# A change to a kernel

A Trainium2 kernel in raw Bass. Each change is traced through the code before it is run; then its result is given, and at the end why.

## The inputs

From the reference program:

~~~python
kernel_name = 'mk_cond_resid_d1_seqx_r2_3a38c0'
_drawn_inputs = setup_inputs
def setup_inputs(seed: int=0):
    np.random.seed(seed)
    _w = jnp.asarray
    def _rec_inputs():
        import jax
        import jax.numpy as jnp
        _rk = jax.random.key(seed)
        x = -0.0003929 + 0.9999 * jax.random.normal(jax.random.fold_in(_rk, 1), (8, 1024, 512), jnp.float32)
        _lenS = 1024 - jax.random.randint(jax.random.fold_in(_rk, 7), (8,), 0, max(1, 1024 // 4) + 1, jnp.int32)
        _lenS2 = 1024 - jax.random.randint(jax.random.fold_in(_rk, 8), (8,), 0, max(1, 1024 // 4) + 1, jnp.int32)
        itok_BxS_2_50255 = jax.random.randint(jax.random.fold_in(_rk, 11), (8, 1024), 2, 25128, jnp.int32)
        cond_1024 = -0.00920427 + 1.00102 * jax.random.normal(jax.random.fold_in(_rk, 12), (8, 512), jnp.float32)
        return (x, itok_BxS_2_50255, cond_1024)
    x, itok_BxS_2_50255, cond_1024 = _rec_inputs()
    def _L0_cond_setup():
        import jax, jax.numpy as jnp
        import numpy as np
        HASH_PRIME = 5099
        MIN_CAPACITY = 4
        key = jax.random.key(seed)
        ks = jax.random.split(key, 8)
        B, T, D, F, E = (8, 1024, 512, 1024, 16)
        return {'x': jax.random.normal(ks[0], (B, T, D), dtype=jnp.float32), 'token_ids': jax.random.randint(ks[1], (B, T), 0, 50257, dtype=jnp.int32), 'shift_state': jax.random.normal(ks[2], (B, D), dtype=jnp.float32), 'time_maa_k': jax.random.uniform(ks[3], (D,), dtype=jnp.float32), 'time_maa_r': jax.random.uniform(ks[4], (D,), dtype=jnp.float32), 'w_recept': jax.random.normal(ks[5], (D, D), dtype=jnp.float32) * 0.02, 'w_key': jax.random.normal(ks[6], (E, D, F), dtype=jnp.float32) * 0.02, 'w_value': jax.random.normal(ks[7], (E, F, D), dtype=jnp.float32) * 0.02}
    _L0_cond_all = _L0_cond_setup()
    _L0_cond_in = {k: v for k, v in _L0_cond_all.items() if k in ('time_maa_k', 'time_maa_r', 'w_recept', 'w_key', 'w_value')}
    del _L0_cond_all
    return {'x': x, 'itok_BxS_2_50255': itok_BxS_2_50255, 'cond_1024': cond_1024, 'L0_cond_time_maa_k': _L0_cond_in['time_maa_k'], 'L0_cond_time_maa_r': _L0_cond_in['time_maa_r'], 'L0_cond_w_recept': _L0_cond_in['w_recept'], 'L0_cond_w_key': _L0_cond_in['w_key'], 'L0_cond_w_value': _L0_cond_in['w_value']}
def setup_inputs(seed=0):
    import zlib
    import numpy as np
    out = dict(_drawn_inputs(seed))
    spreads = {}
    factors = {'cond_1024': 8.0, 'L0_cond_time_maa_r': 8.0, 'L0_cond_w_recept': 6.101}
    for name, (base, spread) in spreads.items():
        noise = np.random.default_rng([zlib.crc32(name.encode()), seed]).standard_normal(out[name].shape)
        drawn = base * np.exp(spread * noise) if base else spread * noise
        out[name] = jnp.asarray(drawn.astype(out[name].dtype))
    for name, factor in factors.items():
        out[name] = (out[name] * factor).astype(out[name].dtype)
    return out
~~~

## The kernel

This version passes the check below. Parts that the changes do not touch are left out, as marked.

~~~python
import math
from contextlib import ExitStack
import concourse.bass as bass
from concourse import mybir
F32 = mybir.dt.float32
F32R = mybir.dt.float32r
BF16 = mybir.dt.bfloat16
I32 = mybir.dt.int32
ALU = mybir.AluOpType
ACT = mybir.ActivationFunctionType
AX_X = mybir.AxisListType.X
HASH_PRIME = 5099
P = 128
RAW_SLOTS = 3
H_SLOTS = 3
X_SLOTS = 3
BLOCK = 32
MIX_SLOTS = 5
JB = 2
def moe_token_shift(nc, x, pairs, xs_t, ids, maa_k, maa_r, w_recept_t, w_key, w_value, out, gates):
    B, T = ids.shape
    E, D, F = w_key.shape
    N = B * T
    C = N // E
    J = N // P
    ST = C // P
    A = N // P
    G = N // C
    Q = P // BLOCK
    DQ = D // Q
    SB = C // BLOCK
    GB = T // C
    JG = J // JB
    KD, KF = D // P, F // P
    assert E & (E - 1) == 0 and E * C == N and T & (T - 1) == 0 and T % J == 0 and T % C == 0
    assert D == 512 and F == 2 * D and ST == KD == Q == 4 and KF == 8 and G == 16
    assert DQ == KD * BLOCK
    unhash = pow(HASH_PRIME, -1, E)
    CHUNK = F
    FPC = CHUNK // D
    NCH = KD + KF // FPC
    N_CONST = 8
    PE_COUNT, PE_DROP, PE_INVERT, PE_SPREAD = 12, 22, 41, 44
    DVE_ROUTE = (6, 8, 14, 16, 18, 19, 24, 25, 26, 28, 29, 30, 32, 33, 34, 36, 37, 42, 45)
    HALF = C // 2
    WARM = 8
    SIG_AFTER = [g * KD + min(5 + g, 2 * KD - 1) for g in range(G)]
    FIRST_XK = (60, 61, 62, 63)
    FIRST_KEY = (46, 49, 52, 55)
    with ExitStack() as ctx:
        def sb(name, shape, dt):
            return ctx.enter_context(nc.sbuf_tensor(name, shape, dt))
        def psum(name):
            return ctx.enter_context(nc.psum_tensor(name, [P, 512], F32))
        def sem(name):
            return ctx.enter_context(nc.semaphore(name))
        ident = sb("ident", [P, P], F32)
        maar = sb("maar", [P, KD], F32)
        keep_r = sb("keep_r", [P, KD], F32)
        maak = sb("maak", [P, KD], F32)
        sigmoid_table = sb("sigmoid_table", [P, 1], F32)
        mask = sb("mask", [P, A], F32)
        row_tok = sb("row_tok", [P, A], I32)
        row_pair = sb("row_pair", [P, E * SB], I32)
        raw = sb("raw", [P, RAW_SLOTS, CHUNK], F32)
        gate = sb("gate", [P, ST, D], F32)
        phase1_words = []
        with ExitStack() as phase1:
            def p1(name, shape, dt=F32):
                phase1_words.append(math.prod(shape[1:]))
                return phase1.enter_context(nc.sbuf_tensor(name, shape, dt))
# ... lines 72 to 75 left out
            mix = p1("mix", [P, MIX_SLOTS, C])
            xr_hi = p1("xr_hi", [P, 2, KD, C], F32R)
            xr_lo = p1("xr_lo", [P, 2, KD, C], F32R)
        pair_odd = sb("pair_odd", [P, SB, 2 * DQ], F32)
        wv_hi = sb("wv_hi", [P, KF, D], F32R)
        wv_lo = sb("wv_lo", [P, KF, D], F32R)
        hid = sb("hid", [P, H_SLOTS, C], F32)
        h_hi = sb("h_hi", [P, KF, C], F32R)
        h_lo = sb("h_lo", [P, KF, C], F32R)
        sb("phase1_rest", [P, sum(phase1_words) - 4 * KF * C - H_SLOTS * C - SB * 2 * DQ], F32)
        with ExitStack() as routing:
            def rt(name, shape, dt=F32):
                return routing.enter_context(nc.sbuf_tensor(name, shape, dt))
# ... lines 89 to 96 left out
            totals = rt("totals", [P, E], BF16)
            drop_total = rt("drop_total", [P, 1], BF16)
            index_b = rt("index_b", [P, P, JB], BF16)
            index_j = rt("index_j", [P, J], BF16)
            oh_b = rt("oh_b", [P, JG, P, JB], BF16)
            oh_a = rt("oh_a", [P, JG, A, JB], BF16)
            oh_aw = rt("oh_aw", [P, JG, 2, A, JB], BF16)
            b_b = rt("b_b", [P, J], BF16)
            a_b = rt("a_b", [P, J], BF16)
            wide = {name: rt(name, [P, J], dt) for name, dt in (
                ("id_i", I32), ("id_low", I32), ("id_low_b", BF16), ("e_i", I32), ("e_f", F32),
                ("slot_keep", F32), ("within", F32), ("keep", F32), ("drop", F32), ("drop_cum", F32),
                ("drop_rank", F32), ("slot_drop", F32), ("slot_diff", F32), ("slot_i", I32),
# ... lines 110 to 113 left out
            empty = rt("empty", [P, E])
            empty_incl = rt("empty_incl", [P, E])
            empty_excl = rt("empty_excl", [P, E])
            lane = rt("lane", [P, 1])
            slot_pos = rt("slot_pos", [P, ST])
            select = rt("select", [P, Q, Q, BLOCK])
            lane_i = rt("lane_i", [P, 1], I32)
            quarter_i = rt("quarter_i", [P, 1], I32)
            quarter = rt("quarter", [P, 1])
            tok_j = rt("tok_j", [P, A])
            tok_f = rt("tok_f", [P, A])
            zeros = rt("zeros", [P, P + C], BF16)
        id_i = wide["id_i"][:, :]
        wk_hi = sb("wk_hi", [P, KD, F], F32R)
        wk_lo = sb("wk_lo", [P, KD, F], F32R)
        xrow = sb("xrow", [P, ST, D], F32)
        pair_even = sb("pair_even", [P, SB, 2 * DQ], F32)
        prev_t = sb("prev_t", [P, 2, C], F32)
        cur_t = sb("cur_t", [P, 2, C], F32)
        xk_hi = sb("xk_hi", [P, KD, C], F32R)
        xk_lo = sb("xk_lo", [P, KD, C], F32R)
        pair = [pair_even, pair_odd]
        group_gate = [gate, wr_raw]
        acc = [psum(f"acc{i}") for i in range(4)]
        rt_bank = psum("rt_bank")
        count_ps = rt_bank[:, 0:2 * E]
        drop_ps = rt_bank[:, 2 * E:2 * E + 1]
        inv_ps = rt_bank[:, P:P + 2 * A]
        tok_ps = rt_bank[:, 2 * P:2 * P + Q * A]
        s_ids = sem("s_ids")
        s_maak = sem("s_maak")
        s_wrec = [sem(f"s_wrec{k}") for k in range(KD)]
# ... lines 146 to 156 left out
        s_xg = [sem(f"s_xg{b}") for b in range(X_SLOTS)]
        s_store = [sem(f"s_store{b}") for b in range(2)]
        s_cur = [sem(f"s_cur{t}") for t in range(ST)]
        s_pair = [sem(f"s_pair{b}") for b in range(2)]
        s_gat = [sem(f"s_gat{t}") for t in range(ST)]
        s_scat = [sem(f"s_scat{t}") for t in range(ST)]
        s_zero = sem("s_zero")
        s_ident = sem("s_ident")
        s_table = sem("s_table")
        s_const = sem("s_const")
        s_index = sem("s_index")
        s_route = sem("s_route")
        s_totals = sem("s_totals")
        s_drops = sem("s_drops")
        s_count = sem("s_count")
        s_oh = sem("s_oh")
        s_inv = sem("s_inv")
        s_tok = sem("s_tok")
        s_spread = sem("s_spread")
        s_rows = sem("s_rows")
        s_wrhi = sem("s_wrhi")
        s_wrlo = sem("s_wrlo")
        s_hi_right = sem("s_hi_right")
        s_mix = sem("s_mix")
# ... lines 181 to 186 left out
        s_block = sem("s_block")
# ... lines 188 to 201 left out
        def _(sp):
            def load_group(g, k):
                first = g * C + g // GB
                rows = slice(k * P, (k + 1) * P)
                if g == 0 and k == 0:
                    sp.dma_start(xT[:, 0, 0, 1 + HALF:1 + C], xs_t[rows, 1 + HALF:1 + C]).then_inc(
                        s_x[0][0], 16)
                else:
                    sp.dma_start(xT[:, g % X_SLOTS, k, :],
                                 xs_t[rows, first:first + 1 + C]).then_inc(s_x[g % X_SLOTS][k], 16)
            def load_whole_group(g):
                sp.wait_ge(s_mix, KD * (g - X_SLOTS + 1))
                first = g * C + g // GB
                sp.dma_start(xT[:, g % X_SLOTS, :, :],
                             xs_t[:, first:first + 1 + C].rearrange("(k p) n -> p k n", p=P)).then_inc(
                                 s_xg[g % X_SLOTS], 16)
            def store_gates(g):
                sp.wait_ge(s_sig, (g + 1) * ST)
                sp.dma_start(gates[g * C:(g + 1) * C, :].rearrange("(t p) d -> p t d", p=P),
                             group_gate[g % 2][:, :, :]).then_inc(s_store[g % 2], 16)
            key = w_key.rearrange("e (k p) f -> e k p f", p=P)
            value = w_value.rearrange("e (c i p) d -> e c p i d", p=P, i=FPC)
            def load_weight(n):
                e, c = divmod(n, NCH)
                if n >= RAW_SLOTS:
                    sp.wait_ge(s_wlo, n - RAW_SLOTS + 1)
                slot = raw[:, n % RAW_SLOTS, :]
                if c < KD:
                    sp.dma_start(slot, key[e, c]).then_inc(s_raw[n % RAW_SLOTS], 16)
                else:
                    sp.dma_start(slot.rearrange("p (i d) -> p i d", i=FPC),
                                 value[e, c - KD]).then_inc(s_raw[n % RAW_SLOTS], 16)
            def load_w_recept(k):
                sp.dma_start(wr_raw[:, k, :], w_recept_t[k * P:(k + 1) * P, :]).then_inc(s_wrec[k], 16)
            sp.dma_start(xT[:, 0, 0, 0:1 + HALF], xs_t[0:P, 0:1 + HALF]).then_inc(s_x_left, 16)
            load_w_recept(0)
            load_group(0, 0)
            for k in range(1, KD):
                load_group(0, k)
                load_w_recept(k)
            for k in range(KD):
                load_group(1, k)
            sp.dma_start(id_i, ids.rearrange("b (q j) -> (b q) j", j=J)).then_inc(s_ids, 16)
            sp.dma_start(maak[:, :], maa_k[:, :]).then_inc(s_maak, 16)
            for k in range(KD):
                load_group(2, k)
            for g in range(G):
                if g == 3:
                    for n in range(RAW_SLOTS):
                        load_weight(n)
                if g + X_SLOTS < G:
                    load_whole_group(g + X_SLOTS)
                for c in range(KD):
                    if FIRST_KEY[c] // KD == g:
                        load_weight(RAW_SLOTS + c)
                store_gates(g)
            for n in range(RAW_SLOTS + KD, E * NCH):
                load_weight(n)
        @block.gpsimd
        def _(pool):
            small_ints = {"allow_small_or_imprecise_dtypes": True}
            pool.memset(ident[:, :], 0.0).then_inc(s_zero, 1)
            pool.wait_ge(s_zero, 1)
            pool.affine_select(out=ident[:, :], in_=ident[:, :], compare_op=ALU.not_equal, fill=1.0,
                               base=0, pattern=[[-1, P]], channel_multiplier=1).then_inc(s_ident, 1)
            pool.iota(residue[:, :], [[unhash, E]], base=0, channel_multiplier=0).then_inc(s_table, 1)
            pool.wait_ge(s_maar, 16)
            pool.tensor_scalar(keep_r[:, :], maar[:, :], -1.0, 1.0, ALU.mult, ALU.add).then_inc(s_keep, 1)
            pool.wait_ge(s_mix_left, 1)
            pool.tensor_copy(xr_hi[:, 0, 0, 0:HALF], mix[:, 0, 0:HALF]).then_inc(s_hi_left, 1)
            pool.wait_ge(s_mix, 1)
            pool.tensor_copy(xr_hi[:, 0, 0, HALF:C], mix[:, 0, HALF:C]).then_inc(s_hi_right, 1)
            pool.memset(segment[:, :, :], 1.0).then_inc(s_zero, 1)
            pool.wait_ge(s_zero, 2)
            pool.memset(segment[:, :, 0:1], 0.0).then_inc(s_table, 1)
            pool.memset(tri[:, :], 1.0).then_inc(s_zero, 1)
            pool.memset(ones[:, :], 1.0).then_inc(s_const, 1)
            pool.wait_ge(s_zero, 3)
            pool.affine_select(out=tri[:, :], in_=tri[:, :], compare_op=ALU.is_gt, fill=0.0,
                               base=0, pattern=[[1, P]], channel_multiplier=-1).then_inc(s_const, 1)
            pool.iota(slot_base[:, :], [[C, E]], base=-1, channel_multiplier=0,
                      **small_ints).then_inc(s_const, 1)
            pool.memset(wide["ones_j"][:, :], 1.0).then_inc(s_const, 1)
            pool.iota(lane[:, :], [[0, 1]], base=0, channel_multiplier=1,
                      **small_ints).then_inc(s_const, 1)
            pool.iota(lane_i[:, :], [[0, 1]], base=0, channel_multiplier=1).then_inc(s_const, 1)
            pool.iota(slot_pos[:, :], [[P, ST]], base=0, channel_multiplier=1,
                      **small_ints).then_inc(s_const, 1)
            pool.iota(index_j[:, :], [[1, J]], base=0, channel_multiplier=0,
                      **small_ints).then_inc(s_const, 1)
            pool.iota(index_b[:, :, :], [[1, P], [0, JB]], base=0, channel_multiplier=0,
                      **small_ints).then_inc(s_index, 1)
            def gather(table, e, t, rows, dst, s):
                a = e * ST + t
                pool.indirect_dma_start(dst, None, table,
                                        bass.IndirectOffsetOnAxis(rows[:, a:a + 1], 0)).then_inc(s, 16)
            def gather_cur(e, t):
                if e > 0:
                    pool.wait_ge(s_scat[t], 16 * e)
                gather(x, e, t, row_tok, xrow[:, t, :], s_cur[t])
            def gather_gate(e, t):
                if e > 0:
                    pool.wait_ge(s_res, (e - 1) * ST + t + 1)
                gather(gates, e, t, row_tok, gate[:, t, :], s_gat[t])
            def gather_pairs(e):
                if e >= 2:
                    pool.wait_ge(s_block, 2 * KD * (e - 1))
                for i in range(SB):
                    a = e * SB + i
                    pool.indirect_dma_start(pair[e % 2][:, i, :], None, pairs,
                                            bass.IndirectOffsetOnAxis(row_pair[:, a:a + 1], 0)).then_inc(
                                                s_pair[e % 2], 16)
            def scatter(e, t):
                a = e * ST + t
                pool.wait_ge(s_res, e * ST + t + 1)
                pool.indirect_dma_start(out, bass.IndirectOffsetOnAxis(row_tok[:, a:a + 1], 0),
                                        xrow[:, t, :], None).then_inc(s_scat[t], 16)
            pool.wait_ge(s_rows, 1)
            gather_pairs(0)
            for t in range(ST):
                gather_cur(0, t)
            pool.wait_ge(s_mix, G * KD)
            gather_pairs(1)
            for b in range(2):
                pool.wait_ge(s_store[b], 16 * (G // 2))
            for t in range(ST):
                gather_gate(0, t)
            for e in range(E):
                if e + 2 < E:
                    gather_pairs(e + 2)
                for t in range(ST):
                    scatter(e, t)
                    if e + 1 < E:
# ... lines 335 to 343 left out
        def weight_dst(n, key, value):
            c = n % NCH
            return key[:, c, :] if c < KD else value[:, (c - KD) * FPC:(c - KD + 1) * FPC, :].rearrange(
                "p i d -> p (i d)")
        @block.scalar
        def _(act):
# ... lines 350 to 362 left out
            def split_xr(n):
                g, k = divmod(n, KD)
                act.wait_ge(s_mix, n + 1)
                if g >= 2:
                    act.wait_ge(s_R, ST * (g - 1))
                act.copy(xr_hi[:, g % 2, k, :], mix[:, n % MIX_SLOTS, :]).then_inc(s_rhi, 1)
            def sigmoids(g):
                for t in range(ST):
                    act.wait_ge(s_R, g * ST + t + 1)
                    if g == 1 and t == 0:
                        act.wait_ge(s_wrlo, KD)
                    if g > 1:
                        act.wait_ge(s_store[g % 2], 16 * (g // 2))
                    act.activation(group_gate[g % 2][:, t, :], acc[t][:, :], ACT.Sigmoid).then_inc(s_sig, 1)
            def split_weight(n):
                e, c = divmod(n, NCH)
                act.wait_ge(s_raw[n % RAW_SLOTS], 16 * (n // RAW_SLOTS + 1))
                if n == 0:
                    act.wait_ge(s_rows, 1)
                if e > 0 and c == 0:
                    act.wait_ge(s_U, KF * e)
                if n == KD:
                    act.wait_ge(s_store[1], 16 * (G // 2))
                if e > 0 and c == KD:
                    act.wait_ge(s_D, ST * e)
                act.copy(weight_dst(n, wk_hi, wv_hi), raw[:, n % RAW_SLOTS, :]).then_inc(s_whi, 1)
            def split_xk(e, k):
                act.wait_ge(s_xk, e * KD + k + 1)
                if e > 0:
                    act.wait_ge(s_U, KF * e)
                act.copy(xk_hi[:, k, :], prev_t[:, k % 2, :]).then_inc(s_xhi, 1)
            def relu(n):
                act.wait_ge(s_U, n + 1)
                if n >= H_SLOTS:
                    act.wait_ge(s_hlo, n - H_SLOTS + 1)
                act.activation(hid[:, n % H_SLOTS, :], acc[n % 4][:, :], ACT.Relu).then_inc(s_relu, 1)
            def split_hidden(n):
                act.wait_ge(s_sq, n + 1)
                act.copy(h_hi[:, n % KF, :], hid[:, n % H_SLOTS, :]).then_inc(s_hhi, 1)
            def split_w_recept(k):
                act.wait_ge(s_wrec[k], 16)
                act.copy(wr_hi[:, k, :], wr_raw[:, k, :]).then_inc(s_wrhi, 1)
# ... lines 405 to 444 left out
        def _(dve):
            steps = [0]
            v = {name: t[:, :] for name, t in wide.items()}
            def step(ins, read_next=True):
                steps[0] += 1
                ins.then_inc(s_route, 1)
                if read_next:
                    dve.wait_ge(s_route, steps[0])
            def over_j(w):
                return w[:, :].unsqueeze(2).to_broadcast([P, w.shape[1], J])
            def over(w, n):
                return w.unsqueeze(1).to_broadcast([P, n, w.shape[1]])
            def by_group(w, n):
                return w.rearrange("p (g i) -> p g i", i=JB).unsqueeze(2).to_broadcast(
                    [P, w.shape[1] // JB, n, JB])
            def each_group(w, n):
                return w.unsqueeze(1).to_broadcast([P, n, w.shape[1], JB])
            def by_slots(w):
                return w[:, :, :].rearrange("p e j -> p j e")
            def routing():
# ... lines 465 to 473 left out
                dve.wait_ge(s_table, 2)
                dve.wait_ge(s_const, N_CONST)
                step(dve.tensor_tensor_scan(cum[:, :, :].rearrange("p e j -> p (e j)"),
                                            segment[:, :, :].rearrange("p e j -> p (e j)"),
# ... lines 478 to 526 left out
                for q in range(4):
                    js = slice(q * J // 4, (q + 1) * J // 4)
                    gs = slice(q * JG // 4, (q + 1) * JG // 4)
                    step(dve.tensor_tensor(oh_b[:, gs, :, :], by_group(b_b[:, js], P),
                                           each_group(index_b[:, :, :], JG // 4), ALU.is_equal), q == 3)
                    yield
                step(dve.tensor_tensor(oh_a[:, :, :, :], by_group(a_b[:, :], A),
                                       each_group(index_b[:, 0:A, :], JG), ALU.is_equal))
                yield
                step(dve.tensor_scalar(oh_aw[:, :, 0, :, :], oh_a[:, :, :, :], lane[:, 0:1], None,
                                       ALU.mult), False)
                yield
                dve.tensor_tensor(oh_aw[:, :, 1, :, :], oh_a[:, :, :, :], by_group(index_j[:, :], A),
                                  ALU.mult).then_inc(s_oh, 1)
                step(dve.tensor_tensor(mask[:, :].rearrange("p (e t) -> p e t", t=ST),
                                       slot_pos[:, :].unsqueeze(1).to_broadcast([P, E, ST]),
                                       filled[:, :].unsqueeze(2).to_broadcast([P, E, ST]), ALU.is_lt),
                     False)
                yield
                dve.wait_ge(s_ident, 1)
                step(dve.tensor_copy(select[:, :, :, :],
                                     ident[:, :].rearrange("p (b r) -> p b r", b=Q).unsqueeze(2)
                                     .to_broadcast([P, Q, Q, BLOCK])), False)
                dve.wait_ge(s_inv, 1)
                step(dve.tensor_copy(tok_j[:, :], inv_ps[:, A:2 * A]))
                dve.scalar_tensor_tensor(tok_f[:, :], inv_ps[:, 0:A], float(J), tok_j[:, :],
                                         ALU.mult, ALU.add).then_inc(s_tok, 1)
                dve.wait_ge(s_tok, 1)
                step(dve.tensor_copy(row_tok[:, :], tok_f[:, :]))
                step(dve.tensor_scalar(quarter_i[:, :], lane_i[:, :], BLOCK.bit_length() - 1, None,
                                       ALU.logical_shift_right))
                step(dve.tensor_copy(quarter[:, :], quarter_i[:, :]))
                yield
                dve.wait_ge(s_spread, 1)
                dve.tensor_scalar(row_pair[:, :].rearrange("p (a b) -> p b a", b=Q),
                                  tok_ps[:, :].rearrange("p (b a) -> p b a", b=Q), float(Q),
                                  quarter[:, 0:1], ALU.mult, ALU.add).then_inc(s_rows, 1)
                yield
            def mix_left():
                slot = mix[:, 0, 0:HALF]
                before, here = xT[:, 0, 0, 0:HALF], xT[:, 0, 0, 1:1 + HALF]
                factor = maar[:, 0:1]
                dve.wait_ge(s_x_left, 16)
                dve.tensor_tensor(slot, before, here, ALU.subtract).then_inc(s_left, 1)
                dve.wait_ge(s_left, 1)
                dve.wait_ge(s_maar, 16)
                dve.scalar_tensor_tensor(slot, slot, factor, here, ALU.mult, ALU.add).then_inc(s_mix_left, 1)
            def split_left():
                dve.wait_ge(s_hi_left, 1)
                dve.tensor_tensor(xr_lo[:, 0, 0, 0:HALF], mix[:, 0, 0:HALF],
                                  xr_hi[:, 0, 0, 0:HALF].bitcast(F32), ALU.subtract).then_inc(s_lo_left, 1)
            def mix_xr(n):
                g, k = divmod(n, KD)
                first = HALF if n == 0 else 0
                slot = mix[:, n % MIX_SLOTS, first:C]
                dve.wait_ge(s_term, n + 1)
                dve.scalar_tensor_tensor(slot, xT[:, g % X_SLOTS, k, first:C], maar[:, k:k + 1],
                                         slot, ALU.mult, ALU.add).then_inc(s_mix, 1)
            def split_xr(n):
                g, k = divmod(n, KD)
                first = HALF if n == 0 else 0
                if n == 0:
                    dve.wait_ge(s_hi_right, 1)
                else:
                    dve.wait_ge(s_rhi, n)
                dve.tensor_tensor(xr_lo[:, g % 2, k, first:C], mix[:, n % MIX_SLOTS, first:C],
                                  xr_hi[:, g % 2, k, first:C].bitcast(F32),
                                  ALU.subtract).then_inc(s_rlo, 1)
            def split_weight(n):
                dve.wait_ge(s_whi, n + 1)
                dve.tensor_tensor(weight_dst(n, wk_lo, wv_lo), raw[:, n % RAW_SLOTS, :],
                                  weight_dst(n, wk_hi, wv_hi).bitcast(F32), ALU.subtract).then_inc(s_wlo, 1)
            def mix_xk(e, c):
                n = e * KD + c
                prev, cur = prev_t[:, c % 2, :], cur_t[:, c % 2, :]
                if c == 0:
                    dve.wait_ge(s_pair[e % 2], 16 * SB * (e // 2 + 1))
                if n >= 2:
                    dve.wait_ge(s_xlo, n - 1)
                for half, dst in enumerate((prev, cur)):
                    first = half * DQ + c * BLOCK
                    dve.transpose(dst.rearrange("p (s r) -> p s r", r=BLOCK),
                                  pair[e % 2][:, :, first:first + BLOCK]).then_inc(s_block, 1)
                dve.wait_ge(s_block, 2 * n + 2)
                dve.tensor_tensor(prev, prev, cur, ALU.subtract).then_inc(s_xdiff, 1)
                dve.wait_ge(s_xdiff, n + 1)
                dve.scalar_tensor_tensor(prev, prev, maak[:, c:c + 1], cur,
                                         ALU.mult, ALU.add).then_inc(s_xk, 1)
            def split_xk(e, k):
                dve.wait_ge(s_xhi, e * KD + k + 1)
                dve.tensor_tensor(xk_lo[:, k, :], prev_t[:, k % 2, :], xk_hi[:, k, :].bitcast(F32),
                                  ALU.subtract).then_inc(s_xlo, 1)
            def square(n):
                dve.wait_ge(s_relu, n + 1)
                h = hid[:, n % H_SLOTS, :]
                dve.tensor_tensor(h, h, h, ALU.mult).then_inc(s_sq, 1)
            def split_hidden(n):
                dve.wait_ge(s_hhi, n + 1)
                dve.tensor_tensor(h_lo[:, n % KF, :], hid[:, n % H_SLOTS, :],
                                  h_hi[:, n % KF, :].bitcast(F32), ALU.subtract).then_inc(s_hlo, 1)
            def result(e, t):
                n = e * ST + t
                dve.wait_ge(s_D, n + 1)
                dve.wait_ge(s_gat[t], 16 * (e + 1))
                dve.wait_ge(s_cur[t], 16 * (e + 1))
                dve.scalar_tensor_tensor(gate[:, t, :], acc[t][:, :], mask[:, n:n + 1], gate[:, t, :],
                                         ALU.mult, ALU.mult).then_inc(s_y, 1)
                dve.wait_ge(s_y, n + 1)
                dve.tensor_tensor(xrow[:, t, :], gate[:, t, :], xrow[:, t, :], ALU.add).then_inc(s_res, 1)
            def split_w_recept(k):
                dve.wait_ge(s_wrhi, k + 1)
                dve.tensor_tensor(wr_lo[:, k, :], wr_raw[:, k, :], wr_hi[:, k, :].bitcast(F32),
                                  ALU.subtract).then_inc(s_wrlo, 1)
# ... lines 640 to 708 left out
        def _(pe):
            def triple(bank, hi, lo, m_hi, m_lo, first, last):
                pe.matmul(bank[:, :], hi, m_hi, start=first, stop=False)
                pe.matmul(bank[:, :], hi, m_lo, start=False, stop=False)
                return pe.matmul(bank[:, :], lo, m_hi, start=False, stop=last)
            def warm():
                pe.wait_ge(s_zeros, 1)
                for i in range(WARM):
                    pe.matmul(rt_bank[:, :], zeros[:, 0:P], zeros[:, P:P + C], start=True, stop=True)
            def first_pass(k, tiles, stationary, moving, first=False):
                for t in tiles:
                    pe.matmul(acc[t][:, :], stationary[:, 0, k, t * P:(t + 1) * P], moving[:, k, :],
                              start=first, stop=False)
# ... lines 722 to 735 left out
            def receptance_passes(k):
                pe.wait_ge(s_wrhi, k + 1)
                pe.wait_ge(s_rhi, k)
                first_pass(k, range(ST), xr_hi, wr_hi)
                pe.wait_ge(s_rlo, k + 1)
                first_pass(k, range(ST), xr_lo, wr_hi)
                pe.wait_ge(s_wrlo, k + 1)
                first_pass(k, range(ST), xr_hi, wr_lo)
            def receptance(g, k):
                pe.wait_ge(s_rlo, g * KD + k + 1)
                if g == 0:
                    pe.wait_ge(s_wrlo, k + 1)
                for t in range(ST):
                    if g > 0 and k == 0:
                        pe.wait_ge(s_sig, (g - 1) * ST + t + 1)
                    rows = slice(t * P, (t + 1) * P)
                    mm = triple(acc[t], xr_hi[:, g % 2, k, rows], xr_lo[:, g % 2, k, rows],
                                wr_hi[:, k, :], wr_lo[:, k, :], k == 0, k == KD - 1)
                    if k == KD - 1:
                        mm.then_inc(s_R, 1)
            def count():
                pe.wait_ge(s_totals, 1)
                pe.matmul(count_ps[:, 0:E], tri[:, :], totals[:, :], start=True, stop=True)
                pe.matmul(count_ps[:, E:2 * E], ones[:, :], totals[:, :], start=True,
                          stop=True).then_inc(s_count, 1)
            def count_drops():
                pe.wait_ge(s_drops, 1)
                pe.matmul(drop_ps[:, 0:1], tri[:, :], drop_total[:, :], start=True,
                          stop=True).then_inc(s_count, 1)
            def invert():
                pe.wait_ge(s_oh, 1)
                for j in range(J):
                    jg, i = divmod(j, JB)
                    mm = pe.matmul(inv_ps[:, 0:2 * A], oh_b[:, jg, :, i],
                                   oh_aw[:, jg, :, :, i].rearrange("p h a -> p (h a)"),
                                   start=(j == 0), stop=(j == J - 1))
                mm.then_inc(s_inv, 1)
            def spread():
                pe.wait_ge(s_tok, 1)
                for b in range(Q):
                    mm = pe.matmul(tok_ps[:, b * A:(b + 1) * A],
                                   select[:, b, :, :].rearrange("p q r -> p (q r)"), tok_f[:, :],
                                   start=True, stop=True)
                mm.then_inc(s_spread, 1)
            def up(e, m):
                n = e * KF + m
                if m >= 4:
                    pe.wait_ge(s_relu, n - 3)
                elif e == 0:
                    pe.wait_ge(s_sig, (G - 1) * ST + m + 1)
                else:
                    pe.wait_ge(s_y, (e - 1) * ST + m + 1)
                cols = slice(m * P, (m + 1) * P)
                for k in range(KD):
                    if m == 0:
                        pe.wait_ge(s_wlo, e * NCH + k + 1)
                        pe.wait_ge(s_xlo, e * KD + k + 1)
                    mm = triple(acc[m % 4], wk_hi[:, k, cols], wk_lo[:, k, cols], xk_hi[:, k, :],
                                xk_lo[:, k, :], k == 0, k == KD - 1)
                mm.then_inc(s_U, 1)
            def down(e, t):
                pe.wait_ge(s_relu, e * KF + 5 + t)
                rows = slice(t * P, (t + 1) * P)
                for k in range(KF):
                    if t == 0:
                        if k % FPC == 0:
                            pe.wait_ge(s_wlo, e * NCH + KD + k // FPC + 1)
                        pe.wait_ge(s_hlo, e * KF + k + 1)
                    mm = triple(acc[t], h_hi[:, k, rows], h_lo[:, k, rows], wv_hi[:, k, :], wv_lo[:, k, :],
                                k == 0, k == KF - 1)
                mm.then_inc(s_D, 1)
            warm()
            for g in range(G):
                for k in range(KD):
                    if g == 0 and k == 0:
                        receptance_left()
                    elif g == 0 and k < KD - 1:
                        receptance_passes(k)
                    else:
                        receptance(g, k)
                    for part, at in ((count, PE_COUNT), (count_drops, PE_DROP),
                                     (invert, PE_INVERT), (spread, PE_SPREAD)):
                        if g * KD + k == at:
                            part()
            for e in range(E):
# ... lines 821 to 824 left out
def kernel(**inputs):
# ... lines 826 to 832 left out
    B, T, D = x.shape
    E, _, F = w_key.shape
    xs = _np.concatenate([cond[:, None, :], x], axis=1)
    q, c, r = P // BLOCK, D // P, BLOCK
    arrays = {
        "x": _np.ascontiguousarray(x).reshape(B * T, D),
        "pairs": _np.stack([xs[:, :-1].reshape(B, T, q, D // q), x.reshape(B, T, q, D // q)],
                           axis=3).reshape(B * T * q, 2 * D // q),
        "xs_t": _np.ascontiguousarray(xs.reshape(B * (T + 1), D).T),
        "token_ids": _np.ascontiguousarray(inputs["itok_BxS_2_50255"]),
        "time_maa_k": _np.ascontiguousarray(
            _np.asarray(inputs["L0_cond_time_maa_k"]).reshape(q, c, r).transpose(0, 2, 1)).reshape(P, c),
        "time_maa_r": _np.ascontiguousarray(
            _np.asarray(inputs["L0_cond_time_maa_r"]).reshape(c, P).T),
# ... lines 847 to 852 left out
    args = [nc.dram_tensor(name, a.shape, _mybir.dt.from_np(a.dtype), kind="ExternalInput").ap()
            for name, a in arrays.items()]
    out = nc.dram_tensor("out", (B * T, D), _mybir.dt.float32, kind="ExternalOutput").ap()
    gates = nc.dram_tensor("gates", (B * T, D), _mybir.dt.float32, kind="Internal").ap()
# ... lines 857 to 860 left out
~~~

## The check

Each version is built for the chip and then run in the instruction-level simulator with its race detector on. The run must end, and the outputs must be finite and agree with the reference within bounds. A version can fail by a data race, a semaphore race, a deadlock, NaN or inf, wrong values, a read of memory that it has not written, or a refusal by the build. The simulator fills memory that was never written with NaN and refuses most reads of bytes that still belong to an earlier tile. The race detector takes semaphore waits and drains, with what follows from them, as order. Queue order serves between TensorE's matmuls and transposes, except in the row-tile case below; on another engine it does not order a compute instruction's write after an earlier compute instruction's read, whatever the distance. It also counts as data races, when nothing orders them, two engines on one PSUM bank and 32-partition quadrant, reads included; two matmuls from different row tiles of one tiling mode into one bank and quadrant; and two Pool instructions in which different Q7 cores both read or both write the same 16 partitions, the cores being counted from each operand's start partition. A wait on an engine's compute instruction covers its earlier compute instructions. Most reads of SBUF or PSUM bytes last written under another tensor's name are refused, padding included.

## Change 1, to the kernel above

~~~diff
--- before.py
+++ after.py
@@ -39,13 +39,17 @@
     CHUNK = F
     FPC = CHUNK // D
     NCH = KD + KF // FPC
-    N_CONST = 8
-    PE_COUNT, PE_DROP, PE_INVERT, PE_SPREAD = 12, 22, 41, 44
-    DVE_ROUTE = (6, 8, 14, 16, 18, 19, 24, 25, 26, 28, 29, 30, 32, 33, 34, 36, 37, 42, 45)
+    N_CONST = 6
+    EXP_BASE = 63
+    TOKEN_SHIFT = 23 - (J.bit_length() - 1)
+    TOKEN_BASE = EXP_BASE * J
+    PE_COUNT, PE_DROP, PE_INVERT = 12, 22, 40
+    DVE_ROUTE = (6, 8, 14, 16, 18, 19, 24, 25, 26, 28, 29, 30, 32, 33, 34, 36, 41)
     HALF = C // 2
     WARM = 8
     SIG_AFTER = [g * KD + min(5 + g, 2 * KD - 1) for g in range(G)]
     FIRST_XK = (60, 61, 62, 63)
+    LAY_OUT_FIRST = 12
     FIRST_KEY = (46, 49, 52, 55)
     with ExitStack() as ctx:
         def sb(name, shape, dt):
@@ -54,14 +58,12 @@
             return ctx.enter_context(nc.psum_tensor(name, [P, 512], F32))
         def sem(name):
             return ctx.enter_context(nc.semaphore(name))
-        ident = sb("ident", [P, P], F32)
         maar = sb("maar", [P, KD], F32)
         keep_r = sb("keep_r", [P, KD], F32)
         maak = sb("maak", [P, KD], F32)
         sigmoid_table = sb("sigmoid_table", [P, 1], F32)
         mask = sb("mask", [P, A], F32)
         row_tok = sb("row_tok", [P, A], I32)
-        row_pair = sb("row_pair", [P, E * SB], I32)
         raw = sb("raw", [P, RAW_SLOTS, CHUNK], F32)
         gate = sb("gate", [P, ST, D], F32)
         phase1_words = []
@@ -76,7 +78,7 @@
             mix = p1("mix", [P, MIX_SLOTS, C])
             xr_hi = p1("xr_hi", [P, 2, KD, C], F32R)
             xr_lo = p1("xr_lo", [P, 2, KD, C], F32R)
-        pair_odd = sb("pair_odd", [P, SB, 2 * DQ], F32)
+        rows_next = sb("rows_next", [P, ST, 2 * D], F32)
         wv_hi = sb("wv_hi", [P, KF, D], F32R)
         wv_lo = sb("wv_lo", [P, KF, D], F32R)
         hid = sb("hid", [P, H_SLOTS, C], F32)
@@ -97,10 +99,11 @@
             totals = rt("totals", [P, E], BF16)
             drop_total = rt("drop_total", [P, 1], BF16)
             index_b = rt("index_b", [P, P, JB], BF16)
-            index_j = rt("index_j", [P, J], BF16)
+            token_bits = rt("token_bits", [P, J], I32)
+            token_b = rt("token_b", [P, J], BF16)
             oh_b = rt("oh_b", [P, JG, P, JB], BF16)
             oh_a = rt("oh_a", [P, JG, A, JB], BF16)
-            oh_aw = rt("oh_aw", [P, JG, 2, A, JB], BF16)
+            oh_aw = rt("oh_aw", [P, JG, A, JB], BF16)
             b_b = rt("b_b", [P, J], BF16)
             a_b = rt("a_b", [P, J], BF16)
             wide = {name: rt(name, [P, J], dt) for name, dt in (
@@ -114,32 +117,28 @@
             empty = rt("empty", [P, E])
             empty_incl = rt("empty_incl", [P, E])
             empty_excl = rt("empty_excl", [P, E])
-            lane = rt("lane", [P, 1])
             slot_pos = rt("slot_pos", [P, ST])
-            select = rt("select", [P, Q, Q, BLOCK])
-            lane_i = rt("lane_i", [P, 1], I32)
-            quarter_i = rt("quarter_i", [P, 1], I32)
-            quarter = rt("quarter", [P, 1])
-            tok_j = rt("tok_j", [P, A])
-            tok_f = rt("tok_f", [P, A])
+            tok_i = rt("tok_i", [P, A], I32)
             zeros = rt("zeros", [P, P + C], BF16)
         id_i = wide["id_i"][:, :]
         wk_hi = sb("wk_hi", [P, KD, F], F32R)
         wk_lo = sb("wk_lo", [P, KD, F], F32R)
         xrow = sb("xrow", [P, ST, D], F32)
-        pair_even = sb("pair_even", [P, SB, 2 * DQ], F32)
+        pair = sb("pair", [P, SB, 2 * DQ], F32)
         prev_t = sb("prev_t", [P, 2, C], F32)
         cur_t = sb("cur_t", [P, 2, C], F32)
+        with ExitStack() as first:
+            rows_first = first.enter_context(nc.sbuf_tensor("rows_first", [P, ST, 2 * D], F32))
         xk_hi = sb("xk_hi", [P, KD, C], F32R)
         xk_lo = sb("xk_lo", [P, KD, C], F32R)
-        pair = [pair_even, pair_odd]
+        def token_rows(e):
+            return rows_first if e == 0 else rows_next
         group_gate = [gate, wr_raw]
         acc = [psum(f"acc{i}") for i in range(4)]
         rt_bank = psum("rt_bank")
         count_ps = rt_bank[:, 0:2 * E]
         drop_ps = rt_bank[:, 2 * E:2 * E + 1]
-        inv_ps = rt_bank[:, P:P + 2 * A]
-        tok_ps = rt_bank[:, 2 * P:2 * P + Q * A]
+        inv_ps = rt_bank[:, P:P + A]
         s_ids = sem("s_ids")
         s_maak = sem("s_maak")
         s_wrec = [sem(f"s_wrec{k}") for k in range(KD)]
@@ -157,11 +156,11 @@
         s_xg = [sem(f"s_xg{b}") for b in range(X_SLOTS)]
         s_store = [sem(f"s_store{b}") for b in range(2)]
         s_cur = [sem(f"s_cur{t}") for t in range(ST)]
-        s_pair = [sem(f"s_pair{b}") for b in range(2)]
+        s_fetch = [sem(f"s_fetch{t}") for t in range(ST)]
+        s_pair = sem("s_pair")
         s_gat = [sem(f"s_gat{t}") for t in range(ST)]
         s_scat = [sem(f"s_scat{t}") for t in range(ST)]
         s_zero = sem("s_zero")
-        s_ident = sem("s_ident")
         s_table = sem("s_table")
         s_const = sem("s_const")
         s_index = sem("s_index")
@@ -171,8 +170,6 @@
         s_count = sem("s_count")
         s_oh = sem("s_oh")
         s_inv = sem("s_inv")
-        s_tok = sem("s_tok")
-        s_spread = sem("s_spread")
         s_rows = sem("s_rows")
         s_wrhi = sem("s_wrhi")
         s_wrlo = sem("s_wrlo")
@@ -233,6 +230,16 @@
                                  value[e, c - KD]).then_inc(s_raw[n % RAW_SLOTS], 16)
             def load_w_recept(k):
                 sp.dma_start(wr_raw[:, k, :], w_recept_t[k * P:(k + 1) * P, :]).then_inc(s_wrec[k], 16)
+            def lay_out(e):
+                if e > 0:
+                    sp.wait_ge(s_block, 2 * KD * e)
+                for t in range(ST):
+                    sp.wait_ge(s_fetch[t], 16 * (e + 1))
+                for b in range(Q):
+                    for q in range(Q):
+                        sp.dma_start(pair[q * BLOCK:(q + 1) * BLOCK, b:SB:Q, :],
+                                     token_rows(e)[b * BLOCK:(b + 1) * BLOCK, :,
+                                                   q * 2 * DQ:(q + 1) * 2 * DQ]).then_inc(s_pair, 16)
             sp.dma_start(xT[:, 0, 0, 0:1 + HALF], xs_t[0:P, 0:1 + HALF]).then_inc(s_x_left, 16)
             load_w_recept(0)
             load_group(0, 0)
@@ -254,16 +261,18 @@
                 for c in range(KD):
                     if FIRST_KEY[c] // KD == g:
                         load_weight(RAW_SLOTS + c)
+                if g == LAY_OUT_FIRST:
+                    lay_out(0)
                 store_gates(g)
+            lay_out(1)
             for n in range(RAW_SLOTS + KD, E * NCH):
+                if n % NCH == RAW_SLOTS + 2 and n > NCH:
+                    if n // NCH + 1 < E:
+                        lay_out(n // NCH + 1)
                 load_weight(n)
         @block.gpsimd
         def _(pool):
             small_ints = {"allow_small_or_imprecise_dtypes": True}
-            pool.memset(ident[:, :], 0.0).then_inc(s_zero, 1)
-            pool.wait_ge(s_zero, 1)
-            pool.affine_select(out=ident[:, :], in_=ident[:, :], compare_op=ALU.not_equal, fill=1.0,
-                               base=0, pattern=[[-1, P]], channel_multiplier=1).then_inc(s_ident, 1)
             pool.iota(residue[:, :], [[unhash, E]], base=0, channel_multiplier=0).then_inc(s_table, 1)
             pool.wait_ge(s_maar, 16)
             pool.tensor_scalar(keep_r[:, :], maar[:, :], -1.0, 1.0, ALU.mult, ALU.add).then_inc(s_keep, 1)
@@ -272,23 +281,20 @@
             pool.wait_ge(s_mix, 1)
             pool.tensor_copy(xr_hi[:, 0, 0, HALF:C], mix[:, 0, HALF:C]).then_inc(s_hi_right, 1)
             pool.memset(segment[:, :, :], 1.0).then_inc(s_zero, 1)
-            pool.wait_ge(s_zero, 2)
+            pool.wait_ge(s_zero, 1)
             pool.memset(segment[:, :, 0:1], 0.0).then_inc(s_table, 1)
             pool.memset(tri[:, :], 1.0).then_inc(s_zero, 1)
             pool.memset(ones[:, :], 1.0).then_inc(s_const, 1)
-            pool.wait_ge(s_zero, 3)
+            pool.wait_ge(s_zero, 2)
             pool.affine_select(out=tri[:, :], in_=tri[:, :], compare_op=ALU.is_gt, fill=0.0,
                                base=0, pattern=[[1, P]], channel_multiplier=-1).then_inc(s_const, 1)
             pool.iota(slot_base[:, :], [[C, E]], base=-1, channel_multiplier=0,
                       **small_ints).then_inc(s_const, 1)
             pool.memset(wide["ones_j"][:, :], 1.0).then_inc(s_const, 1)
-            pool.iota(lane[:, :], [[0, 1]], base=0, channel_multiplier=1,
-                      **small_ints).then_inc(s_const, 1)
-            pool.iota(lane_i[:, :], [[0, 1]], base=0, channel_multiplier=1).then_inc(s_const, 1)
             pool.iota(slot_pos[:, :], [[P, ST]], base=0, channel_multiplier=1,
                       **small_ints).then_inc(s_const, 1)
-            pool.iota(index_j[:, :], [[1, J]], base=0, channel_multiplier=0,
-                      **small_ints).then_inc(s_const, 1)
+            pool.iota(token_bits[:, :], [[1, J]], base=TOKEN_BASE,
+                      channel_multiplier=J).then_inc(s_const, 1)
             pool.iota(index_b[:, :, :], [[1, P], [0, JB]], base=0, channel_multiplier=0,
                       **small_ints).then_inc(s_index, 1)
             def gather(table, e, t, rows, dst, s):
@@ -303,32 +309,30 @@
                 if e > 0:
                     pool.wait_ge(s_res, (e - 1) * ST + t + 1)
                 gather(gates, e, t, row_tok, gate[:, t, :], s_gat[t])
-            def gather_pairs(e):
-                if e >= 2:
-                    pool.wait_ge(s_block, 2 * KD * (e - 1))
-                for i in range(SB):
-                    a = e * SB + i
-                    pool.indirect_dma_start(pair[e % 2][:, i, :], None, pairs,
-                                            bass.IndirectOffsetOnAxis(row_pair[:, a:a + 1], 0)).then_inc(
-                                                s_pair[e % 2], 16)
+            def gather_rows(e):
+                if e == 1:
+                    pool.wait_ge(s_mix, G * KD)
+                elif e > 1:
+                    pool.wait_ge(s_pair, 16 * SB * e)
+                for t in range(ST):
+                    gather(pairs, e, t, row_tok, token_rows(e)[:, t, :], s_fetch[t])
             def scatter(e, t):
                 a = e * ST + t
                 pool.wait_ge(s_res, e * ST + t + 1)
                 pool.indirect_dma_start(out, bass.IndirectOffsetOnAxis(row_tok[:, a:a + 1], 0),
                                         xrow[:, t, :], None).then_inc(s_scat[t], 16)
             pool.wait_ge(s_rows, 1)
-            gather_pairs(0)
+            gather_rows(0)
             for t in range(ST):
                 gather_cur(0, t)
-            pool.wait_ge(s_mix, G * KD)
-            gather_pairs(1)
+            gather_rows(1)
             for b in range(2):
                 pool.wait_ge(s_store[b], 16 * (G // 2))
             for t in range(ST):
                 gather_gate(0, t)
             for e in range(E):
                 if e + 2 < E:
-                    gather_pairs(e + 2)
+                    gather_rows(e + 2)
                 for t in range(ST):
                     scatter(e, t)
                     if e + 1 < E:
@@ -533,34 +537,20 @@
                 step(dve.tensor_tensor(oh_a[:, :, :, :], by_group(a_b[:, :], A),
                                        each_group(index_b[:, 0:A, :], JG), ALU.is_equal))
                 yield
-                step(dve.tensor_scalar(oh_aw[:, :, 0, :, :], oh_a[:, :, :, :], lane[:, 0:1], None,
-                                       ALU.mult), False)
-                yield
-                dve.tensor_tensor(oh_aw[:, :, 1, :, :], oh_a[:, :, :, :], by_group(index_j[:, :], A),
+                step(dve.tensor_scalar(token_bits[:, :], token_bits[:, :], TOKEN_SHIFT, None,
+                                       ALU.logical_shift_left))
+                step(dve.tensor_copy(token_b[:, :], token_bits[:, :].bitcast(F32)))
+                dve.tensor_tensor(oh_aw[:, :, :, :], oh_a[:, :, :, :], by_group(token_b[:, :], A),
                                   ALU.mult).then_inc(s_oh, 1)
                 step(dve.tensor_tensor(mask[:, :].rearrange("p (e t) -> p e t", t=ST),
                                        slot_pos[:, :].unsqueeze(1).to_broadcast([P, E, ST]),
                                        filled[:, :].unsqueeze(2).to_broadcast([P, E, ST]), ALU.is_lt),
                      False)
                 yield
-                dve.wait_ge(s_ident, 1)
-                step(dve.tensor_copy(select[:, :, :, :],
-                                     ident[:, :].rearrange("p (b r) -> p b r", b=Q).unsqueeze(2)
-                                     .to_broadcast([P, Q, Q, BLOCK])), False)
                 dve.wait_ge(s_inv, 1)
-                step(dve.tensor_copy(tok_j[:, :], inv_ps[:, A:2 * A]))
-                dve.scalar_tensor_tensor(tok_f[:, :], inv_ps[:, 0:A], float(J), tok_j[:, :],
-                                         ALU.mult, ALU.add).then_inc(s_tok, 1)
-                dve.wait_ge(s_tok, 1)
-                step(dve.tensor_copy(row_tok[:, :], tok_f[:, :]))
-                step(dve.tensor_scalar(quarter_i[:, :], lane_i[:, :], BLOCK.bit_length() - 1, None,
+                step(dve.tensor_scalar(tok_i[:, :], inv_ps[:, :].bitcast(I32), TOKEN_SHIFT, None,
                                        ALU.logical_shift_right))
-                step(dve.tensor_copy(quarter[:, :], quarter_i[:, :]))
-                yield
-                dve.wait_ge(s_spread, 1)
-                dve.tensor_scalar(row_pair[:, :].rearrange("p (a b) -> p b a", b=Q),
-                                  tok_ps[:, :].rearrange("p (b a) -> p b a", b=Q), float(Q),
-                                  quarter[:, 0:1], ALU.mult, ALU.add).then_inc(s_rows, 1)
+                dve.tensor_scalar(row_tok[:, :], tok_i[:, :], -TOKEN_BASE, None, ALU.add).then_inc(s_rows, 1)
                 yield
             def mix_left():
                 slot = mix[:, 0, 0:HALF]
@@ -600,13 +590,13 @@
                 n = e * KD + c
                 prev, cur = prev_t[:, c % 2, :], cur_t[:, c % 2, :]
                 if c == 0:
-                    dve.wait_ge(s_pair[e % 2], 16 * SB * (e // 2 + 1))
+                    dve.wait_ge(s_pair, 16 * SB * (e + 1))
                 if n >= 2:
                     dve.wait_ge(s_xlo, n - 1)
                 for half, dst in enumerate((prev, cur)):
                     first = half * DQ + c * BLOCK
                     dve.transpose(dst.rearrange("p (s r) -> p s r", r=BLOCK),
-                                  pair[e % 2][:, :, first:first + BLOCK]).then_inc(s_block, 1)
+                                  pair[:, :, first:first + BLOCK]).then_inc(s_block, 1)
                 dve.wait_ge(s_block, 2 * n + 2)
                 dve.tensor_tensor(prev, prev, cur, ALU.subtract).then_inc(s_xdiff, 1)
                 dve.wait_ge(s_xdiff, n + 1)
@@ -766,17 +756,9 @@
                 pe.wait_ge(s_oh, 1)
                 for j in range(J):
                     jg, i = divmod(j, JB)
-                    mm = pe.matmul(inv_ps[:, 0:2 * A], oh_b[:, jg, :, i],
-                                   oh_aw[:, jg, :, :, i].rearrange("p h a -> p (h a)"),
+                    mm = pe.matmul(inv_ps[:, :], oh_b[:, jg, :, i], oh_aw[:, jg, :, i],
                                    start=(j == 0), stop=(j == J - 1))
                 mm.then_inc(s_inv, 1)
-            def spread():
-                pe.wait_ge(s_tok, 1)
-                for b in range(Q):
-                    mm = pe.matmul(tok_ps[:, b * A:(b + 1) * A],
-                                   select[:, b, :, :].rearrange("p q r -> p (q r)"), tok_f[:, :],
-                                   start=True, stop=True)
-                mm.then_inc(s_spread, 1)
             def up(e, m):
                 n = e * KF + m
                 if m >= 4:
@@ -814,7 +796,7 @@
                     else:
                         receptance(g, k)
                     for part, at in ((count, PE_COUNT), (count_drops, PE_DROP),
-                                     (invert, PE_INVERT), (spread, PE_SPREAD)):
+                                     (invert, PE_INVERT)):
                         if g * KD + k == at:
                             part()
             for e in range(E):
@@ -837,7 +819,7 @@
     arrays = {
         "x": _np.ascontiguousarray(x).reshape(B * T, D),
         "pairs": _np.stack([xs[:, :-1].reshape(B, T, q, D // q), x.reshape(B, T, q, D // q)],
-                           axis=3).reshape(B * T * q, 2 * D // q),
+                           axis=3).reshape(B * T, 2 * D),
         "xs_t": _np.ascontiguousarray(xs.reshape(B * (T + 1), D).T),
         "token_ids": _np.ascontiguousarray(inputs["itok_BxS_2_50255"]),
         "time_maa_k": _np.ascontiguousarray(
~~~

### Trace

1. Hunks, in order.
   - Constants: `N_CONST` 8→6; `EXP_BASE`, `TOKEN_SHIFT`, `TOKEN_BASE`, `LAY_OUT_FIRST` are new; `PE_INVERT` 41→40; `PE_SPREAD` goes; `DVE_ROUTE` 19→17 entries.
   - SBUF: `ident`, `row_pair`, `index_j`, `lane`, `lane_i`, `select`, `quarter*`, `tok_j`, `tok_f` go. `pair_odd`→`rows_next`, `pair_even`→`pair`, `oh_aw` halves. `token_bits`, `token_b`, `tok_i`, `rows_first` are new.
   - PSUM: `inv_ps` is 64 columns and `tok_ps` goes.
   - Semaphores: `s_pair` is now one; `s_fetch[t]` is new; `s_ident`, `s_tok`, `s_spread` go.
   - SP: `lay_out(e)` copies gathered rows into `pair`.
   - Pool: ident setup goes, `s_zero` values change, the iotas change, and `gather_rows` replaces `gather_pairs`.
   - DVE: token index encoded in float bits; the wait in `mix_xk` changes. PE: `invert` narrower, `spread` gone. Host: `pairs` is [B*T, 2D].

2. Sizes: N=8192, C=512, J=A=64, SB=16, ST=Q=KD=4, DQ=128, NCH=8. `rows_next` is 4·1024=4096 words, as `pair_odd` was (16·256), so `phase1_rest` still matches. `pair` keeps 4096. `rows_first` is 4096 words and is freed before `xk_hi` and `xk_lo` (2048 each), which cover the same bytes. Routing shrinks on net, so space does not grow.

3. Counts on Pool. `s_const` is raised by `ones`, `tri`, `slot_base`, `ones_j`, `slot_pos`, `token_bits`: six, equal to `N_CONST`. `s_zero` is 1 after the segment memset and 2 after `tri`, matching the waits. `s_table` still gets two.

4. Is the encoding exact? `TOKEN_SHIFT`=23−6=17 and `TOKEN_BASE`=63·64=4032. Values are 4032+64p+j, from 4032 to 12223, and 12223<<17 is about 1.60e9, below 2^31. The exponent field is 63+p (63..190, finite) and the top six mantissa bits are j. bf16 keeps seven mantissa bits, so `token_b` is exact.
   The product with a 0/1 one-hot is exact, and each (b, a) cell gets one nonzero term because routing is a permutation (its details are left out). The fp32 PSUM word therefore keeps the bits. Shifts work on raw bits; the Trainium skill's VectorE state page says logical shifts are exact on the 32-bit lane. Adding −4032 is fp32 arithmetic below 2^24, giving 64p+j, which is the former lane·J+j. PSUM is read as a 4-byte dtype by VectorE, a legal read.

5. Order around it. `token_bits` is written by Pool before the DVE wait on `s_const`; the shift and the cast each use `step` with a following wait; `oh_aw` raises `s_oh`; PE waits for it; DVE waits for `s_inv`. `tok_i` is stepped before `row_tok` raises `s_rows`. The only later PE write into `rt_bank` was `spread`, now gone, so no bank conflict arises there.

6. Does moving the routing stop DVE? Printed yields fall from 9 to 7, matching 19→17 entries. DVE slot 41 waits for PE's `invert` after `receptance(10,0)`, which needs `sigmoids(9)` at `SIG_AFTER`=43. Formerly slot 45 waited for `spread` at PE 44=(11,0), needing `sigmoids(10)` at 47. Every number is shifted by exactly 4, one group, and all groups concerned use the same steady lines. The new wait has the same lead as one that completed, and no `FIRST_KEY` entry (46 on) precedes it. The engine loops themselves are left out.

7. Is the layout the same? Formerly `pair[q*32+r, 4t+b]` held quarter q of the token in slot row b*32+r of tile t. Now the destination is `pair[q*BLOCK:(q+1)*BLOCK, b:SB:Q, :]`, shape [32,4,256], and the source is rows b*32+r, all t, columns q*256 on. These agree. In the host stack a token's 1024 words are (q, half, 128), so the column slice is right. Partitions appear only in dim 0 on both sides, and all 16 DMAs together fill every byte of `pair`.

8. `s_pair`: 16 DMAs × 16 = 256 per expert, equal to 16·SB. DVE waits 256(e+1). `lay_out(e)` for e>0 waits `s_block` 8e, after both transposes of all four chunks of e−1, so rewriting `pair` is ordered and two rounds never overlap.

9. `rows_next`: `gather_rows(2)` waits 512, i.e. `lay_out(1)` landed. For e=15 it waits 3840, `lay_out(14)` landed. `gather_rows(1)` waits `s_mix` 64, as `gather_pairs(1)` did for the same bytes. `rows_first` is written after `s_rows`, when routing readers are done (PE through `s_inv`, DVE by its own earlier instructions). Its reader `lay_out(0)` is covered by `s_pair` 256 in `mix_xk(0,0)`, ahead of `s_xk` and so ahead of `xk_hi`.

10. Can `lay_out(0)`'s `s_fetch[t]`≥16 be met by `gather_rows(1)`? Both raise the same semaphore. The second gather comes after `s_mix` 64, i.e. `mix_xr(63)`. `mix_xk(0,0)` stands at DVE index 60 and waits for `s_pair` 256, which follows SP's waits. If `mix_xr(63)` is queued after index 60, the order is closed. The DVE loop is left out. Old slot 45 needing ACT index 47 suggests mixes run about two ahead, which puts `mix_xr(63)` near index 61. This remains a residual risk. Later experts are closed by step 9: gather e follows `lay_out(e-1)`.

11. SP stalls. `lay_out(0)` at g=12 follows `load_whole_group(15)` and needs only `s_rows` (slot 41) and the gather. `sigmoids(13)` needs stores 1..11, already issued; store 12 comes later, needed by `sigmoids(14)`. `lay_out(1)` waits `s_block` 8, with weights 0..6 already queued; `mix_xk(0,3)` at 62 needs only key-side work.

12. Steady state: `lay_out(2)` is before n=13, `lay_out(3)` before 21, the last is `lay_out(15)` before 117. `lay_out(2)` needs `mix_xk(1,3)`, whose chain `s_xlo`→`s_xhi` needs `s_U` 8. Weights through 12 are queued by then, so all expert-0 values and expert-1 keys are present. Weight 13 is a value chunk for `down(1)`, after `up(1)`, which itself needs `mix_xk(1,3)`. Pool's `gather_rows(3)` in trip 1 waits `lay_out(2)`, which does not need scatter 1. No cycle appears in the printed lines.

13. Weighing: arithmetic, layout, counts and buffer reuse close. The riskiest new access is the shared `s_fetch[t]` across gathers 0 and 1, closed by `mix_xk`'s `dve.wait_ge(s_pair, 16 * SB * (e + 1))` at index 60, provided the unseen loop queues `mix_xr(63)` after it. The forecast is that the version passes, with a semaphore race as the chief alternative.

Verdict before the run: it passes the check (chance of passing: 79 in 100).

### Result

The version failed with a semaphore race.

~~~text
SemaphoreRace: Pool (I-766) increments semaphore 139:s_fetch0 from 16 to 32 and is not ordered after SP (I-130)'s wait for it >= 16, which can be met by Pool (I-741) (incremented it to 16) and also by this update: on hardware the wait may pass after either.
~~~

## Trying a fix

Step 10 named this. Pool's I-766 (16 to 32) belongs to `gather_rows(1)`, and SP's I-130 is the wait in `lay_out(0)`. `s_mix` at 64 orders neither. A Pool wait for `s_pair` at 256, as later experts already have, supplies the order.

~~~diff
--- before.py
+++ after.py
@@ -313,5 +313,5 @@
                 if e == 1:
                     pool.wait_ge(s_mix, G * KD)
-                elif e > 1:
+                if e > 0:
                     pool.wait_ge(s_pair, 16 * SB * e)
                 for t in range(ST):
~~~

`s_pair` reaches 256 only after all the copies of `lay_out(0)`, which SP issues after its four `s_fetch` waits, so every increment to 32 now follows them. The new wait needs only `gather_rows(0)` and SP's progress to group 12, neither behind `gather_rows(1)`. `lay_out(1)` waits for `s_fetch` at 32, so its `s_pair` increments follow the new wait. The `s_mix` wait stays for the reused bytes. A second fault hidden by the first remains the main risk. Chance of passing: 86 in 100.

The patched version passed the check.

The simulator run ended and reported no race; it was not run on a chip. That SP reaches group 12 without `gather_rows(1)` rests in part on engine loops that are left out; the run, which ended, bears it out. The patch cures the fault and keeps the change. It gives up the overlap of `gather_rows(1)` with `lay_out(0)`, though the two use different buffers. A Pool wait for each `s_fetch[t]` at 16 before `gather_rows(1)` would order the increments as well; no run tried it.

## Why change 1 failed

An increment that a wait did not count is safe when ordered after that wait, or after the increments that it counted; this is how semaphores are checked here. The `s_mix` wait gives neither. Before the change `s_pair[e % 2]` put the first two gathers on separate semaphores, and later ones waited for `s_block`.

On a chip the same order is missing. The Trainium skill's DMA page says a semaphore shared by two DMAs in flight can reach its count before the first has landed, since early engine completions of the second fill it. `lay_out(0)` could then copy stale rows of `rows_first`. It needs gather 1 in flight while gather 0 is incomplete: likely rare, not run.

The trace in hindsight. Step 10 asked the right question and left it as a residual risk. Its "If `mix_xr(63)` is queued after index 60, the order is closed" holds as a condition; what failed is the premise, which rested on a left-out loop and an estimate of "near index 61". The printed `FIRST_XK = (60, 61, 62, 63)` with `s_mix` 64 gave no printed edge from SP's wait to Pool. `gather_rows` itself showed the gap: the `elif e > 1` branch carries the `s_pair` wait and e == 1 skips it. Step 13 then called the access closed "provided" an unseen order held.

Step 9 speaks only of bytes; for those of `rows_next`, `gather_rows(1)`'s `s_mix` wait serves as it did for `gather_pairs(1)`. It does not settle the order on the semaphore. Step 3's counts and step 8's 256 per expert recount correctly, and the patched version leaves them as they were.

To carry over. When a change puts successive rounds of DMA increments on one semaphore, find for every round, the first two included, a wait or an explicit drain that, directly or through other engines, orders the next increment after the previous round's waiter or after the increments that it counted; a wait that protects the destination bytes need not give that order.
